# Hand-fetched gather rows: byte-addressed row copies with precomputed on-chip offsets, a new hand tile, batch and row widths

A Trainium2 kernel in raw Bass, reviewed for correctness before it was run.

## The reference

~~~python
import numpy as np
import jax
import jax.numpy as jnp
def _softmax(x, axis=-1):
    return jax.nn.softmax(x, axis=axis)
def _gelu(x):
    return jax.nn.gelu(x, approximate=True)
def _silu(x):
    return jax.nn.silu(x)
def _sigmoid(x):
    return jax.nn.sigmoid(x)
def _layernorm(x, axis=-1, eps=1e-05):
    m = jnp.mean(x, axis=axis, keepdims=True)
    v = jnp.var(x, axis=axis, keepdims=True)
    return (x - m) / jnp.sqrt(v + eps)
def _scatter_add(tgt, idx, src, axis=0):
    return tgt.at[idx].add(src)
def _segment_sum(src, seg, n):
    return jax.ops.segment_sum(src, seg, n)
kernel_name = 'mk_gnn_resnorm_d2_gnn_r8_042810'
def setup_inputs(seed: int=0):
    np.random.seed(seed)
    _w = jnp.asarray
    def _rec_inputs():
        import jax
        import jax.numpy as jnp
        _gk = jax.random.key(seed)
        x = -0.0001006 + 1 * jax.random.normal(jax.random.fold_in(_gk, 1), (12500, 96), jnp.float32)
        _s = jax.random.randint(jax.random.fold_in(_gk, 2), (200000,), 0, 12500, jnp.int32)
        _d = jax.random.randint(jax.random.fold_in(_gk, 3), (200000,), 0, 12500, jnp.int32)
        _loop = jnp.arange(12500, dtype=jnp.int32)
        src = jnp.concatenate([_s, _d, _loop])
        dst = jnp.concatenate([_d, _s, _loop])
        _o = jnp.argsort(dst, stable=True)
        src = src[_o]
        dst = dst[_o]
        edge_attr_4 = 0.000714719 + 1.00021 * jax.random.normal(jax.random.fold_in(_gk, 11), (412500, 4), jnp.float32)
        edge_weight1 = 0.000614103 + 0.999867 * jax.random.normal(jax.random.fold_in(_gk, 13), (412500, 1), jnp.float32)
        return (x, src, dst, edge_attr_4, edge_weight1)
    x, src, dst, edge_attr_4, edge_weight1 = _rec_inputs()
    def _L0_gnn_setup():
        import jax, jax.numpy as jnp
        import numpy as np
        N = 6250
        E = 100000
        C = 96
        def _lin_params(key, fan_in, fan_out):
            k1, k2 = jax.random.split(key)
            bound = 1.0 / np.sqrt(fan_in)
            W = jax.random.uniform(k1, (fan_in, fan_out), minval=-bound, maxval=bound, dtype=jnp.float32)
            b = jax.random.uniform(k2, (fan_out,), minval=-bound, maxval=bound, dtype=jnp.float32)
            return (W, b)
        def _gine_conv(x, src, dst, e, W1, b1, W2, b2):
            msg = jax.nn.relu(x[src] + e)
            agg = jax.ops.segment_sum(msg, dst, num_segments=x.shape[0])
            h = x + agg
            h = jax.nn.relu(h @ W1 + b1)
            h = jax.nn.relu(h @ W2 + b2)
            return h
        key = jax.random.key(seed)
        ks = jax.random.split(key, 10)
        x = jax.random.normal(ks[0], (N, C), dtype=jnp.float32)
        edge_index = jax.random.randint(ks[1], (2, E), 0, N, dtype=jnp.int64)
        edge_attr = jax.random.normal(ks[2], (E, 1), dtype=jnp.float32)
        W_l0, b_l0 = _lin_params(ks[3], 1, C)
        W_l1, b_l1 = _lin_params(ks[4], C, C)
        W00, b00 = _lin_params(ks[5], C, C)
        W01, b01 = _lin_params(ks[6], C, C)
        W10, b10 = _lin_params(ks[7], C, C)
        W11, b11 = _lin_params(ks[8], C, C)
        return {'x': x, 'edge_index': edge_index, 'edge_attr': edge_attr, 'W_l0': W_l0, 'b_l0': b_l0, 'W_l1': W_l1, 'b_l1': b_l1, 'W00': W00, 'b00': b00, 'W01': W01, 'b01': b01, 'W10': W10, 'b10': b10, 'W11': W11, 'b11': b11}
    _L0_gnn_all = _L0_gnn_setup()
    _L0_gnn_in = {k: v for k, v in _L0_gnn_all.items() if k in ('W_l0', 'b_l0', 'W_l1', 'b_l1', 'W00', 'b00', 'W01', 'b01', 'W10', 'b10', 'W11', 'b11')}
    del _L0_gnn_all
    def _L1_gnn_setup():
        import jax, jax.numpy as jnp
        import numpy as np
        EPS = 1e-05
        def _mlp(h, W, b, gamma, beta):
            h = jax.nn.relu(h @ W + b)
            mu = jnp.mean(h, axis=0)
            var = jnp.mean(jnp.square(h - mu), axis=0)
            return gamma * (h - mu) * jax.lax.rsqrt(var + EPS) + beta
        key = jax.random.key(seed)
        ks = jax.random.split(key, 10)
        N, E, C_in, C_out, E_dim = (6250, 100000, 96, 96, 4)
        x = jax.random.normal(ks[0], (N, C_in), dtype=jnp.float32)
        edge_index = jax.random.randint(ks[1], (2, E), 0, N, dtype=jnp.int64)
        edge_attr = jax.random.normal(ks[2], (E, E_dim), dtype=jnp.float32)
        s = lambda fan_in: 1.0 / np.sqrt(fan_in)
        W_node = jax.random.uniform(ks[3], (C_in, C_out), jnp.float32, -s(C_in), s(C_in))
        b_node = jnp.zeros((C_out,), jnp.float32)
        g_node = jnp.ones((C_out,), jnp.float32)
        beta_node = jnp.zeros((C_out,), jnp.float32)
        W_edge = jax.random.uniform(ks[4], (E_dim, C_out), jnp.float32, -s(E_dim), s(E_dim))
        b_edge = jnp.zeros((C_out,), jnp.float32)
        g_edge = jnp.ones((C_out,), jnp.float32)
        beta_edge = jnp.zeros((C_out,), jnp.float32)
        M_in = 2 * C_in + C_out
        W_msg = jax.random.uniform(ks[5], (M_in, C_out), jnp.float32, -s(M_in), s(M_in))
        b_msg = jnp.zeros((C_out,), jnp.float32)
        g_msg = jnp.ones((C_out,), jnp.float32)
        beta_msg = jnp.zeros((C_out,), jnp.float32)
        return dict(x=x, edge_index=edge_index, edge_attr=edge_attr, W_node=W_node, b_node=b_node, g_node=g_node, beta_node=beta_node, W_edge=W_edge, b_edge=b_edge, g_edge=g_edge, beta_edge=beta_edge, W_msg=W_msg, b_msg=b_msg, g_msg=g_msg, beta_msg=beta_msg)
    _L1_gnn_all = _L1_gnn_setup()
    _L1_gnn_in = {k: v for k, v in _L1_gnn_all.items() if k in ('W_node', 'b_node', 'g_node', 'beta_node', 'W_edge', 'b_edge', 'g_edge', 'beta_edge', 'W_msg', 'b_msg', 'g_msg', 'beta_msg')}
    del _L1_gnn_all
    return {'x': x, 'src': src, 'dst': dst, 'edge_attr_4': edge_attr_4, 'edge_weight1': edge_weight1, 'L0_gnn_W_l0': _L0_gnn_in['W_l0'], 'L0_gnn_b_l0': _L0_gnn_in['b_l0'], 'L0_gnn_W_l1': _L0_gnn_in['W_l1'], 'L0_gnn_b_l1': _L0_gnn_in['b_l1'], 'L0_gnn_W00': _L0_gnn_in['W00'], 'L0_gnn_b00': _L0_gnn_in['b00'], 'L0_gnn_W01': _L0_gnn_in['W01'], 'L0_gnn_b01': _L0_gnn_in['b01'], 'L0_gnn_W10': _L0_gnn_in['W10'], 'L0_gnn_b10': _L0_gnn_in['b10'], 'L0_gnn_W11': _L0_gnn_in['W11'], 'L0_gnn_b11': _L0_gnn_in['b11'], 'L1_gnn_W_node': _L1_gnn_in['W_node'], 'L1_gnn_b_node': _L1_gnn_in['b_node'], 'L1_gnn_g_node': _L1_gnn_in['g_node'], 'L1_gnn_beta_node': _L1_gnn_in['beta_node'], 'L1_gnn_W_edge': _L1_gnn_in['W_edge'], 'L1_gnn_b_edge': _L1_gnn_in['b_edge'], 'L1_gnn_g_edge': _L1_gnn_in['g_edge'], 'L1_gnn_beta_edge': _L1_gnn_in['beta_edge'], 'L1_gnn_W_msg': _L1_gnn_in['W_msg'], 'L1_gnn_b_msg': _L1_gnn_in['b_msg'], 'L1_gnn_g_msg': _L1_gnn_in['g_msg'], 'L1_gnn_beta_msg': _L1_gnn_in['beta_msg']}
def reference(x, src, dst, edge_attr_4, edge_weight1, L0_gnn_W_l0, L0_gnn_b_l0, L0_gnn_W_l1, L0_gnn_b_l1, L0_gnn_W00, L0_gnn_b00, L0_gnn_W01, L0_gnn_b01, L0_gnn_W10, L0_gnn_b10, L0_gnn_W11, L0_gnn_b11, L1_gnn_W_node, L1_gnn_b_node, L1_gnn_g_node, L1_gnn_beta_node, L1_gnn_W_edge, L1_gnn_b_edge, L1_gnn_g_edge, L1_gnn_beta_edge, L1_gnn_W_msg, L1_gnn_b_msg, L1_gnn_g_msg, L1_gnn_beta_msg):
    import jax
    import jax.numpy as jnp
    def _L0_gnn_ref(x, edge_index, edge_attr, W_l0, b_l0, W_l1, b_l1, W00, b00, W01, b01, W10, b10, W11, b11):
        import jax, jax.numpy as jnp
        import numpy as np
        N = 6250
        E = 100000
        C = 96
        def _lin_params(key, fan_in, fan_out):
            k1, k2 = jax.random.split(key)
            bound = 1.0 / np.sqrt(fan_in)
            W = jax.random.uniform(k1, (fan_in, fan_out), minval=-bound, maxval=bound, dtype=jnp.float32)
            b = jax.random.uniform(k2, (fan_out,), minval=-bound, maxval=bound, dtype=jnp.float32)
            return (W, b)
        def _gine_conv(x, src, dst, e, W1, b1, W2, b2):
            msg = jax.nn.relu(x[src] + e)
            agg = jax.ops.segment_sum(msg, dst, num_segments=x.shape[0])
            h = x + agg
            h = jax.nn.relu(h @ W1 + b1)
            h = jax.nn.relu(h @ W2 + b2)
            return h
        src, dst = (edge_index[0], edge_index[1])
        e = jax.nn.relu(edge_attr @ W_l0 + b_l0) @ W_l1 + b_l1
        h = _gine_conv(x, src, dst, e, W00, b00, W01, b01)
        h = jax.nn.relu(h)
        h = _gine_conv(h, src, dst, e, W10, b10, W11, b11)
        h = jax.nn.relu(h)
        return h
    def _L1_gnn_ref(x, edge_index, edge_attr, W_node, b_node, g_node, beta_node, W_edge, b_edge, g_edge, beta_edge, W_msg, b_msg, g_msg, beta_msg):
        import jax, jax.numpy as jnp
        import numpy as np
        EPS = 1e-05
        def _mlp(h, W, b, gamma, beta):
            h = jax.nn.relu(h @ W + b)
            mu = jnp.mean(h, axis=0)
            var = jnp.mean(jnp.square(h - mu), axis=0)
            return gamma * (h - mu) * jax.lax.rsqrt(var + EPS) + beta
        node_feat = _mlp(x, W_node, b_node, g_node, beta_node)
        edge_feat = _mlp(edge_attr, W_edge, b_edge, g_edge, beta_edge)
        row, col = (edge_index[0], edge_index[1])
        message = jnp.concatenate([x[row], x[col], edge_feat], axis=1)
        message = _mlp(message, W_msg, b_msg, g_msg, beta_msg)
        agg = jax.ops.segment_sum(message, col, num_segments=node_feat.shape[0])
        return agg + node_feat
    edge_index = jnp.stack([src, dst])
    x = _layernorm(x + _L0_gnn_ref(x, edge_index, edge_weight1, L0_gnn_W_l0, L0_gnn_b_l0, L0_gnn_W_l1, L0_gnn_b_l1, L0_gnn_W00, L0_gnn_b00, L0_gnn_W01, L0_gnn_b01, L0_gnn_W10, L0_gnn_b10, L0_gnn_W11, L0_gnn_b11), axis=-1)
    x = _layernorm(x + _L1_gnn_ref(x, edge_index, edge_attr_4, L1_gnn_W_node, L1_gnn_b_node, L1_gnn_g_node, L1_gnn_beta_node, L1_gnn_W_edge, L1_gnn_b_edge, L1_gnn_g_edge, L1_gnn_beta_edge, L1_gnn_W_msg, L1_gnn_b_msg, L1_gnn_g_msg, L1_gnn_beta_msg), axis=-1)
    return x
_drawn_inputs = setup_inputs
def setup_inputs(seed=0):
    import zlib
    import numpy as np
    out = dict(_drawn_inputs(seed))
    spreads = {'L1_gnn_b_node': (0.0, 0.1),
     'L1_gnn_g_node': (1.0, 0.6),
     'L1_gnn_beta_node': (0.0, 0.633),
     'L1_gnn_b_edge': (0.0, 0.1),
     'L1_gnn_g_edge': (1.0, 0.2),
     'L1_gnn_beta_edge': (0.0, 0.1),
     'L1_gnn_b_msg': (0.0, 0.1),
     'L1_gnn_g_msg': (1.0, 0.2),
     'L1_gnn_beta_msg': (0.0, 0.1)}
    factors = {'L0_gnn_b00': 3.708, 'L0_gnn_b10': 8.0, 'L0_gnn_b11': 8.0}
    for name, (base, spread) in spreads.items():
        noise = np.random.default_rng([zlib.crc32(name.encode()), seed]).standard_normal(out[name].shape)
        drawn = base * np.exp(spread * noise) if base else spread * noise
        out[name] = jnp.asarray(drawn.astype(out[name].dtype))
    for name, factor in factors.items():
        out[name] = (out[name] * factor).astype(out[name].dtype)
    return out
~~~

## The kernel before

This version passed the check below.

Parts that the change does not touch are left out, as marked.

~~~python
from contextlib import ExitStack
import concourse.bass as bass
from concourse import mybir
F32 = mybir.dt.float32
BF16 = mybir.dt.bfloat16
I32 = mybir.dt.int32
ALU = mybir.AluOpType
ACT = mybir.ActivationFunctionType
AX_X = mybir.AxisListType.X
P = 128
T = 26
W = 112
R = 32
CH = 4
CHUNKS = [(t, min(CH, T - t)) for t in range(0, T, CH)]
NC_ = len(CHUNKS)
V = 4
U = 2
LEAD = 2
EARLY = 2
NB = 4
Q = V * NC_
QH = U * NC_
NODE_TILES = 2
UN = 10
EPS = 1e-5
def slabs_of(edges):
    return -(-edges // (T * P * V)) * V
def inner_steps(n, npad, slabs):
    halves, step = slabs // U, NODE_TILES * P
    steps = min((n * (halves - 1) // halves - P) // step, npad // step, halves - 1)
    return max(steps // (V // U) * (V // U), 0)
GROUPS = [(c, c) for c in range(NC_)]
BATCH = 8
HAND = [(V - 1, 15, ((1, 0, 48), (2, 48, 88), (3, 88, 128)))]
HAND_OF = {"conv0": 1, "conv1": 1, "last": 1}
def hand_rows(tiles, j):
    return [(HAND[h], h, lo, hi) for h in range(tiles) for at, lo, hi in HAND[h][2] if at == j]
def group_tiles(g):
    first, last = GROUPS[g]
    return CHUNKS[first][0], sum(CHUNKS[last])
def pool_tiles(tiles, j, g):
    by_hand = [t for slab, t, _ in HAND[:tiles] if slab == j]
    return [t for t in range(*group_tiles(g)) if t not in by_hand]
def need(eng, sem, count):
    if not isinstance(count, int) or count > 0:
        eng.wait_ge(sem, count)
def opening(k):
    return isinstance(k, int) and k == 0
def repeat(eng, n, body):
# ... lines 51 to 60 left out
class Marks:
    def __init__(self, sem, *names):
        self.sem, self.names = sem, names
    def of(self, ins):
        ins.then_inc(self.sem, 1)
    def wait(self, eng, name, i):
        eng.wait_ge(self.sem, len(self.names) * i + self.names.index(name) + 1)
def staged(eng, iters, width, plan, ahead=None, start=None, side=()):
    parts = V // U
    half = width // parts
# ... lines 71 to 98 left out
def gnn_kernel(nc, a, out):
    NPAD, C = a["x_rows"].shape
    N = a["nodes"]
    E = a["edges"]
    S = slabs_of(E)
    ITERS = S // V
    STEP = NODE_TILES * P
    STEPS = NPAD // STEP
    TILES = NPAD // P
    EPAD = S * T * P
    C1 = C + 1
    D = a["ea_nat"].shape[0]
    KW = a["w_hid0"].shape[0]
    KE = a["w_hid1"].shape[0]
    HEADS = S * NC_
    COLS = EPAD // P
    PAIRS = V // U
    FIRST = ITERS - inner_steps(N, NPAD, S) // PAIRS
    PIECE = COLS // ITERS
    assert STEPS % UN == 0 and COLS % ITERS == 0 and S <= P and N < NPAD and C + R <= P
    ctx = ExitStack()
    with ctx:
        def sb(name, shape, dt=F32, where=ctx):
            return where.enter_context(nc.sbuf_tensor(name, shape, dt))
        stage = [0]
        def pools(where, **banks):
            stage[0] += 1
            return {n: [where.enter_context(nc.psum_tensor(f"ps{stage[0]}_{n}{i}", [P, 512], F32)) for i in range(k)]
                    for n, k in banks.items()}
        class Sems(dict):
            def __init__(self, where, block):
                self.block = block
                where.callback(self.clear)
            def __missing__(self, n):
                self[n] = nc.alloc_semaphore(f"{self.block}_{n}")
# ... lines 134 to 165 left out
        w_fin = sb("w_fin", [C + 2, C])
        node_g = sb("node_g", [P, C])
        node_b = sb("node_b", [P, C])
        is_node = sb("is_node", [P, TILES])
        sumsq = sb("sumsq", [P, C])
        slab_mv = sb("slab_mv", [C, S * 2])
        tmp = sb("tmp", [P, 16])
        lift = sb("lift", [C, C + 2])
        slab_sum = sb("slab_sum", [C, S])
        h1_rows = nc.dram_tensor("h1_rows", (NPAD, C), F32, kind="Internal").ap()
        p_rows = nc.dram_tensor("p_rows", (NPAD, C), F32, kind="Internal").ap()
        q_rows = nc.dram_tensor("q_rows", (NPAD, C), F32, kind="Internal").ap()
        w_parts = nc.dram_tensor("w_parts", (4, EPAD), BF16, kind="Internal").ap()
        ea_parts = nc.dram_tensor("ea_parts", (3 * D + 1, EPAD), BF16, kind="Internal").ap()
        nf_rows = nc.dram_tensor("nf_rows", (NPAD, C), F32, kind="Internal").ap()
        w_hid0_rows = nc.dram_tensor("w_hid0_rows", (KW, C), BF16, kind="Internal").ap()
        near = nc.dram_tensor("near", (S, T * P), BF16, kind="Internal").ap()
        early_idx = [sb(f"early_idx{j}", [P, T], I32) for j in range(V)]
        early_got = [sb(f"early_got{j}", [P, T * C]) for j in range(EARLY)]
        next_pass = {p: {f"idx{j}": nc.alloc_semaphore(f"{p}_idx{j}") for j in range(V)} for p in ("last", "conv1")}
        early = {n: nc.alloc_semaphore(f"early_{n}") for j in range(EARLY) for n in (f"got{j}{g}" for g in range(len(GROUPS)))}
        early |= {n: nc.alloc_semaphore(f"early_{n}") for n in ("const", "cols", "nearout", *(f"idx{j}" for j in range(V)))}
        consts = [(ident, a["ident"]), (node_row, a["node_row"]), (first, a["first"]), (is_node, a["is_node"]),
                  (w_e0, a["w_e0"]),
                  (w_msg_e, a["w_msg_e"]), (b_msg, a["b_msg"]), (gb_edge, a["gb_edge"]),
                  (gb_msg, a["gb_msg"]), (w_wide, a["w_wide"]),
                  (gb_node, a["gb_node"].to_broadcast([P, 2 * C]))]
        for l in range(2):
            for i in range(2):
                consts += [(w_conv[l][i], a[f"w_conv{l}_{i}"]), (b_conv[l][i], a[f"b_conv{l}_{i}"])]
        def load_slab_idx(sp, to, slab, sem):
            sp.dma_start(to[:], a["src_t"][bass.ds(slab, 1)].rearrange("s p t -> (s p) t")).then_inc(sem, 16)
        def gather(gp, table, to, index, t, sem):
            gp.indirect_dma_start(to[:, t * C:(t + 1) * C], None, table, bass.IndirectOffsetOnAxis(index[:, t:t + 1], 0)).then_inc(sem, 16)
        def chain(eng, sem):
            count = [0]
            def go(ins):
                count[0] += 1
                ins.then_inc(sem, 1)
                return count[0]
            def done():
                eng.wait_ge(sem, count[0])
            return go, done
        def split(go, done, v, x, parts):
# ... lines 210 to 215 left out
        class Preparation:
            def __init__(self, where):
                self.dst_i = sb("dst_i", [P, S * T], I32, where)
                self.dst_n = sb("dst_n", [S, T * P], I32, where)
                self.near_f = sb("near_f", [S, T * P], F32, where)
                self.inside = sb("inside", [P, T * P], BF16, where)
                self.heads = sb("heads", [1, HEADS], I32, where)
                self.heads_s = sb("heads_s", [S, NC_], I32, where)
                self.head_s = sb("head_s", [S, NC_], F32, where)
                self.head_f = sb("head_f", [1, HEADS], F32, where)
                self.base_f = sb("base_f", [1, S], F32, where)
                self.due = sb("due", [1, S], F32, where)
                self.ahead = sb("ahead", [1, S], F32, where)
                self.near_b = sb("near_b", [S, T * P], BF16, where)
            def gathers(self, gp, s):
                for j in range(EARLY):
                    gp.wait_ge(early[f"idx{j}"], 16)
                    for g in range(len(GROUPS)):
                        for t in range(*group_tiles(g)):
                            gather(gp, a["x_rows"], early_got[j], early_idx[j], t, early[f"got{j}{g}"])
            def loads(self, sp, s):
                dst_i, dst_n, heads, heads_s, due = self.dst_i, self.dst_n, self.heads, self.heads_s, self.due
                for j in range(V):
                    load_slab_idx(sp, early_idx[j], j, early[f"idx{j}"])
                sp.dma_start(heads[:], a["heads"]).then_inc(s["set_heads"], 16)
                sp.dma_start(heads_s[:], a["heads_s"]).then_inc(s["set_heads"], 16)
                sp.dma_start(due[:], a["due"]).then_inc(s["set_heads"], 16)
                sp.dma_start(dst_i[:], a["dst_t"]).then_inc(s["set_dst"], 16)
                sp.dma_start(dst_n[:], a["dst_n"]).then_inc(s["set_near"], 16)
            def store_near(self, sp, s):
                near_b = self.near_b
                sp.wait_ge(s["set_near"], 32)
                sp.dma_start(near, near_b[:]).then_inc(early["nearout"], 16)
            def load_ones(self, act, s):
                act.dma_start(w_parts[3:4, :], a["is_edge"]).then_inc(s["set_ones"], 16)
                act.dma_start(ea_parts[3 * D:3 * D + 1, :], a["is_edge"]).then_inc(s["set_ones"], 16)
            def load_cols(self, act, s):
                act.wait_ge(s["set_dst"], 16)
                act.wait_ge(s["set_near"], 32)
                act.dma_start(sums[0:C, :], a["x_cols"]).then_inc(early["cols"], 16)
            def products(self, pe, s, base_bank, count_bank):
                base_f = self.base_f
                pe.wait_ge(s["set_base"], 1)
# ... lines 259 to 314 left out
                go(v.tensor_copy(fits[:], tmp[0:1, 2:3]))
                go(v.memset(sums[C:C + 2, :], 1.0))
                done()
                v.drain().then_inc(s["set_fits"], 1)
        def edge_pass(name, table, y=None, split_edges=False, stats=False, last=False):
            K = KE + 1 if last else KW
            HC = C + R if last else C
            M = C1 if last else C
            HANDS = HAND_OF[name]
            with ExitStack() as st:
                if split_edges:
                    w_f = sb(f"{name}_w_f", [P, COLS], F32, st)
                    w_p = [sb(f"{name}_w_p{i}", [P, COLS], BF16, st) for i in range(3)]
                    e_f = sb(f"{name}_e_f", [P, D * PIECE], F32, st)
                    e_p = sb(f"{name}_e_p", [P, 3 * D * PIECE], BF16, st)
                    hid_f = [sb(f"hid_f{i}", [k, C], F32, st) for i, k in enumerate((KW, KE))]
                    pick = [sb(f"pick{i}", [k, 3], F32, st) for i, k in enumerate((KW, KE))]
                    hid_p = [sb(f"hid_p{i}", [KE, C], BF16, st) for i in range(3)]
                    hid_t = sb("hid_t", [KE, C], F32, st)
                    tail_f = sb("tail_f", [KE + 1, R], F32, st)
                    hid_loads = [(hid_f[0], a["w_hid0"]), (hid_f[1], a["w_hid1"]), (pick[0], a["pick0"]),
                                 (pick[1], a["pick1"]), (tail_f, a["tail"])]
                    with ExitStack() as place:
                        prep = Preparation(place)
                idx = early_idx
                got = early_got + [sb(f"{name}_got{j}", [P, T * C], F32, st) for j in range(EARLY, V)]
                AT = 64 if stats else 0
                row = [sb(f"{name}_row{r}", [AT + K, T * P], BF16, st) for r in range(U)]
                hid = [sb(f"{name}_hid{i}", [P, CH * P], F32, st) for i in range(2)]
                msg = [sb(f"{name}_msg{i}", [P, CH * C], F32, st) for i in range(2)] if last else None
                part = [sb(f"{name}_part{i}", [P, 3 * CH * C1], BF16, st) for i in range(NB)]
                folded = sb(f"{name}_folded", [W, C1], F32, st)
                hot = [sb(f"{name}_hot{i}", [P, CH * P], BF16, st) for i in range(2)]
                dst = sb(f"{name}_dst", [P, T], F32, st)
                off = sb(f"{name}_off", [P, CH], F32, st)
# ... lines 350 to 359 left out
                WIDE, TW = 2 * NODE_TILES * C, 2 * NODE_TILES
# ... lines 361 to 376 left out
                if not last:
                    z = sb(f"{name}_z", [C1, STEP], F32, st)
                    END = STEPS - inner_steps(N, NPAD, S)
# ... lines 380 to 408 left out
                NEAR = 3
                def left(k, q):
                    return Q * k + q - 1
                def turn(k, j):
                    return PAIRS * k + j // U
                def load_rows(sp, r, slab):
                    src, n = (ea_parts, 3 * D + 1) if last else (w_parts, 4)
                    at = bass.ds(slab * (T * P), T * P)
                    for i in range(3):
                        sp.dma_start(row[r][AT + i * n:AT + (i + 1) * n, :], src[:, at]).then_inc(s[f"row{r}"], 16)
                    if last:
                        sp.dma_start(row[r][KE:KE + 1, :], near[bass.ds(slab, 1), :]).then_inc(s[f"row{r}"], 16)
                    if stats:
                        for i in range(3):
                            n = 3 * D + 1
                            sp.dma_start(srow[r][i * n:(i + 1) * n, :], ea_parts[:, at]).then_inc(s[f"srow{r}"], 16)
                ROWS = 16 * (4 if last else 3)
                def load_idx(sp, j, slab):
                    load_slab_idx(sp, idx[j], slab, s[f"idx{j}"])
                def load_hand(sp, h, k):
                    sp.dma_start(hand_i[h][:], a["hand"][:, bass.ds((k * len(HAND) + h) * P, P)]).then_inc(s[f"hand_idx{h}"], 16)
                def fetch_rows(sp, k, j, final):
                    for (slab, t, _), h, lo, hi in hand_rows(HANDS, j):
                        sp.wait_ge(s[f"hand_idx{h}"], 16 * (k + 1))
                        sp.nop(nofuse=True)
                        if not opening(k):
                            sp.wait_ge(s["add"], Q * (k - 1) + NC_ * slab + t // CH + 1)
                        sp.nop(nofuse=True)
                        for at in range(lo, hi, BATCH):
                            _, nodes = nc.values_load_multi_w_load_instructions(
                                hand_i[h][0:1, at:at + BATCH], engines=(mybir.EngineType.SP,), min_val=0, max_val=NPAD - 1,
                                skip_runtime_bounds_check_because="src names rows of the table, and the padding its last one")
                            for p, node in zip(range(at, at + BATCH), nodes):
                                sp.dma_start(got[slab][p:p + 1, t * C:(t + 1) * C], table[bass.ds(node, 1), :]).then_inc(s[f"hand{h}"], 16)
                        if hi == P and not final:
                            load_hand(sp, h, k + 1)
                w_hid = w_hid1 if last else w_hid0_at if stats else w_hid0
                def hidden(pe, r, q, n):
                    t0, nt = CHUNKS[q % NC_]
                    need(pe, s["rhid"], n)
                    if last:
                        need(pe, s["hot_t"], n)
                    pe.matmul(ps["hid"][0][0:HC, 0:nt * P], w_hid[:], row[r][AT:AT + K, t0 * P:(t0 + nt) * P],
# ... lines 452 to 505 left out
                def square_message(act, q, b, n, sq_free):
# ... lines 507 to 509 left out
                    act.activation(tiles_of(sq[b], nt, C), tiles_of(msg[b], nt, C), ACT.Square).then_inc(s["sq"], 1)
                def batch_statistics(v, slab, q, b, n):
                    nt = CHUNKS[q % NC_][1]
                    c = q % NC_
# ... lines 514 to 517 left out
                    if c == NC_ - 1:
# ... lines 519 to 521 left out
                        v.bn_aggr(mv1[:], parts[:]).then_inc(s["flush"], 1)
                        v.wait_ge(s["flush"], slab + 1)
                        v.tensor_copy(slab_mv[:, bass.ds(slab * 2, 2)], mv1[:]).then_inc(s["keep"], 1)
                def add_gathered(v, j, q, b, n):
                    t0, nt = CHUNKS[q % NC_]
                    v.wait_ge(s["pre"], n + 1)
                    at = ps["pre"][b][:, 0:nt * C]
                    v.tensor_tensor(at, at, got[j][:, t0 * C:(t0 + nt) * C], ALU.add).then_inc(s["add"], 1)
                def add_squares(v, q, b, n):
                    nt = CHUNKS[q % NC_][1]
# ... lines 532 to 534 left out
                def prepare(v):
# ... lines 536 to 560 left out
                    if split_edges:
# ... lines 562 to 567 left out
                        go(v.memset(w_hid1[:], 0.0))
                        v.wait_ge(s["hf"], 16 * len(hid_loads))
                        for x, m, to in ((hid_f[0], pick[0], w_hid0[:]), (hid_f[1], pick[1], w_hid1[0:KE, 0:C])):
                            K = x.shape[0]
# ... lines 572 to 577 left out
                            go(v.scalar_tensor_tensor(out=to, in0=hid_p[2][0:K, :], scalar=m[:, 2:3], in1=hid_t[0:K, :],
                                                      op0=ALU.mult, op1=ALU.add))
                            done()
                        go(v.tensor_copy(w_hid1[:, C:C + R], tail_f[:]))
                        v.wait_ge(s["const"], 16 * len(consts))
                        v.wait_ge(s["wp2"], len(cuts))
                        go(v.tensor_copy(iota, node_row[:]))
                        done()
                        v.wait_ge(s["cols"], 16)
                    v.drain().then_inc(s["init"], 1)
                    v.sem_inc(s["step"], 1)
                    v.sem_inc(s["n_out"], 1)
                def fold_edges(v):
                    go, done = chain(v, s["fold"])
                    mv3 = slab_mv[:].rearrange("p (s m) -> p m s", m=2)
                    go(v.tensor_tensor(slab_sq[:], mv3[:, 0, :], mv3[:, 0, :], ALU.mult))
                    done()
                    go(v.tensor_tensor(slab_sq[:], slab_sq[:], mv3[:, 1, :], ALU.add))
                    done()
# ... lines 597 to 632 left out
                START = max(1, ITERS - STEPS // PAIRS) if last else FIRST
# ... lines 634 to 641 left out
                def node_y(i):
                    return y[:, bass.ds(i * (NODE_TILES * C), NODE_TILES * C)]
                def store_rows(act, i, table, tile):
                    act.dma_start(table[node_cols(i), :].rearrange("(t p) c -> p t c", p=P),
                                  tile.rearrange("p (t c) -> p t c", c=C)).then_inc(s["n_out"], 16)
# ... lines 647 to 798 left out
                ENDS = range(0 if last else END // 2)
# ... lines 800 to 876 left out
                def vector_end(v):
# ... lines 878 to 896 left out
                    for w in ENDS:
# ... lines 898 to 900 left out
                        v.scalar_tensor_tensor(out=shift_end[w][:], in0=mv_end[w][:].rearrange("p (t m) -> p m t", m=2)[:, 0, :],
                                               scalar=-1.0, in1=rstd_end[w][:], op0=ALU.mult, op1=ALU.mult).then_inc(s["e_norm"], 1)
                        v.wait_ge(s["e_norm"], 2 * w + 2)
                        for t in range(TW):
                            v.tensor_scalar(xs_end[w][:, t * C:(t + 1) * C], end_y(w)[:, t * C:(t + 1) * C], rstd_end[w][:, t:t + 1],
                                            shift_end[w][:, t:t + 1], ALU.mult, ALU.add).then_inc(s["e_x"], 1)
                    for w in ENDS:
                        v.wait_ge(s["e_nf"], w + 1)
                        for t in range(TW):
                            tile = end_at(w) // P + t
                            v.tensor_scalar(nf_end[w][:, t * C:(t + 1) * C], one[w][:, t * C:(t + 1) * C], 0.0, is_node[:, tile:tile + 1],
                                            ALU.max, ALU.mult).then_inc(s["e_rf"], 1)
                    add_end(v, nf_end, acc[0], s["e_rf"], TW, s["e_acc0"])
                    add_end(v, sq_end, acc[1], s["e_sq"], 1, s["e_acc1"])
                def add_end(eng, x, to, ready, each, sem):
                    n = 0
                    for w in ENDS:
                        eng.wait_ge(ready, each * (w + 1))
                        for h in range(2):
                            need(eng, sem, n)
                            eng.tensor_tensor(to[:], to[:], x[w][:, h * NODE_TILES * C:(h + 1) * NODE_TILES * C],
                                              ALU.add).then_inc(sem, 1)
                            n += 1
                    eng.wait_ge(sem, n)
                def sync_end(sp):
                    if split_edges:
                        for w in ENDS:
                            sp.wait_ge(s["e_rows"], w + 1)
                            sp.dma_start(end_rows(h1_rows, w, TW), rows_of(rows_end[w], TW)).then_inc(s["e_out"], 16)
                        sp.wait_ge(s["e_out"], 16 * len(ENDS))
                        sp.wait_ge(s["n_out"], 16 * (STEPS - END) + 1)
                        return
                    sp.dma_start(p_rows[NPAD - 1:NPAD, :], none[:]).then_inc(s["pad"], 16)
                    for w in ENDS:
                        sp.wait_ge(s["e_rows"], 2 * (w + 1))
                        full = TW - (1 if w == len(ENDS) - 1 else 0)
                        sp.dma_start(end_rows(p_rows, w, full), rows_of(rows_end[w], full)).then_inc(s["e_out"], 16)
                        if full < TW:
                            sp.dma_start(p_rows[NPAD - P:NPAD - 1, :], rows_end[w][0:P - 1, full * C:TW * C]).then_inc(s["e_out"], 16)
                    for w in ENDS:
                        sp.wait_ge(s["e_rf"], TW * (w + 1))
                        sp.dma_start(end_rows(nf_rows, w, TW), rows_of(nf_end[w], TW)).then_inc(s["e_out"], 16)
                    sp.wait_ge(s["e_out"], 16 * (3 * len(ENDS) + 1))
                    sp.wait_ge(s["pad"], 16)
                    sp.wait_ge(s["n_out"], 48 * (STEPS - END) + 1)
                def gpsimd_end(gp):
                    if stats:
                        gp.wait_ge(s["e_a"], len(ENDS))
                        gp.memset(sums[0:C, NPAD - END * STEP:NPAD], 0.0).then_inc(s["e_clear"], 1)
                        gp.wait_ge(s["e_clear"], 1)
                def end_steps(eng):
# ... lines 952 to 956 left out
                def node_steps(eng, lo, summed):
# ... lines 958 to 966 left out
                    if eng is nc.tensor and not last:
                        for sem, count in summed:
                            eng.wait_ge(sem, count)
                        eng.nop(nofuse=True)
                    if stages and lo < STEPS:
# ... lines 972 to 974 left out
                def sync_windows(sp):
                    def free(sem, k, j):
                        if not opening(k) or j >= U:
                            sp.wait_ge(s[sem], Q * k + NC_ * (j - U + 1))
                            sp.nop(nofuse=True)
                    def landed(k, j):
                        for g in range(len(GROUPS)):
                            sp.wait_ge(s[f"got{j}{g}"], 16 * len(pool_tiles(HANDS, j, g)) * k)
                            sp.nop(nofuse=True)
                    def slab_idx(k, j):
# ... lines 985 to 996 left out
                    def slab_rows(k, j):
# ... lines 998 to 1002 left out
                        if last:
                            free("pre", k, j)
                            _, firsts = nc.values_load_multi_w_load_instructions(
                                head_i[0:1, bass.ds((k * V + j) * NC_, NC_)], engines=(mybir.EngineType.SP,), min_val=0, max_val=N - R,
                                skip_runtime_bounds_check_because="head_i is clamped where it is made")
                            for c, h in enumerate(firsts):
                                sp.dma_start(w_q[r][C:C + R, c * C:(c + 1) * C], q_rows[bass.ds(h, R), :]).then_inc(s[f"q{r}"], 16)
                    if not split_edges:
                        for j in range(V - LEAD, V):
                            load_idx(sp, j, j)
                    for h in range(HANDS):
                        load_hand(sp, h, 0)
                    def body(k, late, final=False):
                        if split_edges:
                            load_piece(sp, k)
                            if opening(k):
                                sp.wait_ge(s["wout"], 48)
                        for j in range(V):
                            if late and last and j % U == 0:
                                load_features(sp, (k - START) * PAIRS + j // U)
                            next_idx(k, j, final)
                            slab_rows(k, j)
                            fetch_rows(sp, k, j, final)
                        if split_edges:
                            store_parts(sp, k)
                    phases(sp, ITERS - 1, START, body)
                    body(ITERS - 1, 2, final=True)
                    if split_edges:
                        sp.wait_ge(s["init"], 1)
                        sp.dma_start(w_hid0_rows, w_hid0[:]).then_inc(s["whid"], 16)
                        sp.wait_ge(s["whid"], 16)
                        sp.wait_ge(s["eout"], 48 * ITERS)
                def load_piece(sp, k):
                    if not opening(k):
                        sp.wait_ge(s["estep"], k)
                        sp.nop(nofuse=True)
                    sp.dma_start(e_f[:].rearrange("p (d i) -> p d i", d=D),
                                 a["ea_nat"][:, :, bass.ds(k * PIECE, PIECE)].rearrange("d p i -> p d i")).then_inc(s["ef"], 16)
                def store_parts(sp, k):
                    sp.wait_ge(s["estep"], k + 1)
# ... lines 1043 to 1064 left out
                def gpsimd_windows(gp):
                    def close(k, q, i):
# ... lines 1067 to 1072 left out
                        if not opening(k) or count > 0:
                            gp.wait_ge(s[sem], count)
                            gp.nop(nofuse=True)
                    def body(k, near=False):
                        for j in range(V):
                            for g, (_, end) in enumerate(GROUPS):
                                if not opening(k):
                                    gp.wait_ge(s["add"], Q * (k - 1) + NC_ * j + end + 1)
                                if g == 0:
                                    gp.wait_ge(s[f"idx{j}"], 16 * (k + 1))
# ... lines 1083 to 1213 left out
                NW = TILES
# ... lines 1215 to 1291 left out
                def vector_general(v):
                    if split_edges:
                        repeat(v, ITERS, lambda k: split_piece(v, k))
                    def body(k):
# ... lines 1296 to 1299 left out
                        if last:
                            v.tensor_scalar(q_idx[:], dst[:], 0.0, None, ALU.max).then_inc(s["qidx"], 1)
                        for c, (t0, nt) in enumerate(CHUNKS):
                            n = k * NC_ + c
# ... lines 1304 to 1310 left out
                            if last:
                                if c == 0:
                                    v.wait_ge(s["qgot"], 16 * T * (k + 1))
                                at = got[0][:, t0 * C:(t0 + nt) * C]
                                v.tensor_tensor(at, at, got[1][:, t0 * C:(t0 + nt) * C], ALU.add).then_inc(s["qadd"], 1)
                                v.wait_ge(s["qadd"], 2 * n + 1)
                                at3 = at.rearrange("p (t c) -> p t c", c=C)
                                v.tensor_tensor(at3, at3, c_all[:].unsqueeze(1).to_broadcast([P, nt, C]), ALU.add).then_inc(s["qadd"], 1)
                                v.wait_ge(s["qadd"], 2 * n + 2)
                            add_gathered(v, 0, c, 0, n)
# ... lines 1321 to 1334 left out
                            if last:
                                add_squares(v, c, 0, n)
                        v.drain().then_inc(s["slab"], 1)
                    repeat(v, S, body)
                    if last:
                        v.tensor_reduce(slab_sum[:, 0:1], sums[0:C, :], AX_X, ALU.add).then_inc(s["ssum"], 1)
                        v.wait_ge(s["ssum"], 1)
                def both(eng, windows, general):
# ... lines 1343 to 1345 left out
                    def in_general():
# ... lines 1347 to 1351 left out
                        if stats and eng is nc.sync:
                            eng.dma_start(p_rows[NPAD - 1:NPAD, :], none[:]).then_inc(s["pad"], 16)
                            eng.wait_ge(s["pad"], 16)
                    flag = eng.value_load(fits[:], min_val=0, max_val=1)
# ... lines 1356 to 1366 left out
                def _(sp):
                    if split_edges:
                        prep.loads(sp, s)
                        sp.dma_start(w_f[:], a["w_nat"].rearrange("o p i -> (o p) i")).then_inc(s["wf"], 16)
                        for to, src in hid_loads:
                            sp.dma_start(to[:], src).then_inc(s["hf"], 16)
                        prep.store_near(sp, s)
                        for to, src in consts:
                            sp.dma_start(to[:], src).then_inc(s["const"], 16)
                        sp.wait_ge(s["nearout"], 16)
                        sp.wait_ge(s["set_fits"], 1)
                        sp.nop(nofuse=True)
                    if stats:
                        sp.dma_start(y[:], a["x_tiles"]).then_inc(s["x"], 16)
                        sp.dma_start(w_hid0_at, w_hid0_rows).then_inc(s["whid"], 16)
                        sp.wait_ge(s["whid"], 16)
                        sp.nop(nofuse=True)
                    both(sp, sync_windows, sync_general)
                @block.gpsimd
# ... lines 1386 to 1407 left out
                def _(act):
                    if split_edges:
# ... lines 1410 to 1415 left out
                        act.wait_ge(s["set_ones"], 32)
                        act.wait_ge(s["wx"], len(cuts))
                        for i in (1, 2):
                            for c, (bank, at) in enumerate(cuts):
                                act.wait_ge(s[f"wrest{i - 1}"], c + 1)
                                act.copy(w_p[i][:, at], bank).then_inc(s[f"wp{i}"], 1)
                        for i in range(3):
                            act.wait_ge(s[f"wp{i}"], len(cuts))
                            act.dma_start(w_parts[i:i + 1, :].rearrange("o (p i) -> (o p) i", p=P), w_p[i][:]).then_inc(s["wout"], 16)
                    if last:
# ... lines 1426 to 1456 left out
        def finish(y):
            BANK, BANKS, TURN = 5, 4, 10
            ON_POOL, LAST_POOL, LAST_DVE = 5, 3, 3
            GS, PAIRS_OF = TILES // BANK, TURN // BANK
            HS = TILES // TURN
            assert TILES % TURN == 0 and BANK * C <= 512
            with ExitStack() as st:
# ... lines 1464 to 1524 left out
                def _(v):
# ... lines 1526 to 1538 left out
                    def scales(h):
# ... lines 1540 to 1542 left out
                        v.scalar_tensor_tensor(out=turn_of(shift, h), in0=moment(h, 0), scalar=-1.0, in1=turn_of(rstd, h),
                                               op0=ALU.mult, op1=ALU.mult).then_inc(s["shift"], 1)
                    def normalize_last(h):
                        v.wait_ge(s["shift"], h + 1)
                        for t in shares(h)[1]:
                            v.tensor_scalar(tile(t), tile(t), rstd[:, t:t + 1], shift[:, t:t + 1],
                                            ALU.mult, ALU.add).then_inc(s["dve_n"], 1)
                    go, done = chain(v, s["dve"])
                    go(v.tensor_reduce(tmp[0:C, 8:9], slab_sum[:], AX_X, ALU.add))
# ... lines 1552 to 1576 left out
                def _(sp):
                    for h in range(HS):
                        sp.wait_ge(s["n"], sum(len(shares(i)[0]) for i in range(h + 1)))
                        sp.wait_ge(s["pool"], sum(len(shares(i)[2]) for i in range(h + 1)))
                        if h == HS - 1:
                            sp.wait_ge(s["dve_n"], LAST_DVE)
# ... lines 1583 to 1590 left out
def kernel(x, src, dst, edge_attr_4, edge_weight1, **w):
# ... lines 1592 to 1594 left out
    N, C = x.shape
    E = src.shape[0]
    S = slabs_of(E)
    EPAD = S * T * P
    NPAD = -(-N // (UN * NODE_TILES * P)) * UN * NODE_TILES * P
# ... lines 1600 to 1607 left out
    def parts_of(W, b):
        return np.tile(np.concatenate([W, W, W, b]), (3, 1))
    D = edge_attr_4.shape[1]
# ... lines 1611 to 1617 left out
    tail[3 * D] = -np.arange(R)
    tail[-1] = 1
    W_msg = np.asarray(w["L1_gnn_W_msg"])
    zero = np.zeros((1, C), f32)
    arrays = {
        "x_rows": rows,
        "x_tiles": rows.reshape(-1, P, C).transpose(1, 0, 2).reshape(P, -1),
        "x_cols": rows.T,
        "src_t": src_p.transpose(0, 2, 1),
        "hand": np.stack([src_p[slab::V, t] for slab, t, _ in HAND], axis=1).reshape(1, -1),
        "dst_t": dst_p.transpose(2, 0, 1).reshape(P, S * T),
        "dst_n": dst_p.reshape(S, T * P),
        "heads": heads.reshape(1, -1),
        "heads_s": heads,
        "due": due,
        "w_nat": padded(edge_weight1, EPAD, 0).reshape(1, P, -1),
        "ea_nat": padded(edge_attr_4, EPAD, 0).T.reshape(D, P, -1),
        "is_edge": (np.arange(EPAD) < E).astype(mybir.dt.np(BF16)).reshape(1, -1),
        "ident": np.eye(P, dtype=f32),
        "node_row": np.tile(np.arange(P, dtype=f32), (P, 1)),
        "is_node": (np.arange(NPAD) < N).astype(f32).reshape(-1, P).T,
        "first": np.tile(np.arange(0, NPAD, P, dtype=f32), (P, 1)),
# ... lines 1640 to 1659 left out
    aps = {n: nc.dram_tensor(n, v.shape, mybir.dt.from_np(v.dtype), kind="ExternalInput").ap() for n, v in arrays.items()}
    out = nc.dram_tensor("out", (NPAD, C), F32, kind="ExternalOutput").ap()
# ... lines 1662 to 1665 left out
~~~

## The change

The tile of each trip that the sync engine fetches row by row moves to the last tile of the fourth slab, in batches of 16. Node numbers are read from `src_t` once, multiplied by the row size in bytes on the vector engine, and kept in the DRAM tensor `hand_at`, so each row copy can use a loaded register directly as its byte offset. The copies become byte copies whose length is chosen per pass (384, 389 or 388), with two spare floats at the end of the `got` tiles and one spare row at the end of `h1_rows` and `p_rows` to take the surplus. The host-made `hand` input disappears.

~~~diff
--- before.py
+++ after.py
@@ -3,8 +3,9 @@
 from concourse import mybir
 F32 = mybir.dt.float32
 BF16 = mybir.dt.bfloat16
 I32 = mybir.dt.int32
+U8 = mybir.dt.uint8
 ALU = mybir.AluOpType
 ACT = mybir.ActivationFunctionType
 AX_X = mybir.AxisListType.X
 P = 128
@@ -30,11 +31,13 @@
     halves, step = slabs // U, NODE_TILES * P
     steps = min((n * (halves - 1) // halves - P) // step, npad // step, halves - 1)
     return max(steps // (V // U) * (V // U), 0)
 GROUPS = [(c, c) for c in range(NC_)]
-BATCH = 8
-HAND = [(V - 1, 15, ((1, 0, 48), (2, 48, 88), (3, 88, 128)))]
+BATCH = 16
+HAND = [(V - 1, T - 1, ((1, 0, 48), (2, 48, 96), (3, 96, P)))]
 HAND_OF = {"conv0": 1, "conv1": 1, "last": 1}
+ROW_BYTES = {"conv0": 384, "conv1": 389, "last": 388}
+SPARE = 2
 def hand_rows(tiles, j):
     return [(HAND[h], h, lo, hi) for h in range(tiles) for at, lo, hi in HAND[h][2] if at == j]
 def group_tiles(g):
     first, last = GROUPS[g]
@@ -171,10 +174,12 @@
         slab_mv = sb("slab_mv", [C, S * 2])
         tmp = sb("tmp", [P, 16])
         lift = sb("lift", [C, C + 2])
         slab_sum = sb("slab_sum", [C, S])
-        h1_rows = nc.dram_tensor("h1_rows", (NPAD, C), F32, kind="Internal").ap()
-        p_rows = nc.dram_tensor("p_rows", (NPAD, C), F32, kind="Internal").ap()
+        h1_all = nc.dram_tensor("h1_rows", (NPAD + 1, C), F32, kind="Internal").ap()
+        p_all = nc.dram_tensor("p_rows", (NPAD + 1, C), F32, kind="Internal").ap()
+        h1_rows, p_rows = h1_all[0:NPAD, :], p_all[0:NPAD, :]
+        hand_at = nc.dram_tensor("hand_at", (len(HAND), ITERS * P), I32, kind="Internal").ap()
         q_rows = nc.dram_tensor("q_rows", (NPAD, C), F32, kind="Internal").ap()
         w_parts = nc.dram_tensor("w_parts", (4, EPAD), BF16, kind="Internal").ap()
         ea_parts = nc.dram_tensor("ea_parts", (3 * D + 1, EPAD), BF16, kind="Internal").ap()
         nf_rows = nc.dram_tensor("nf_rows", (NPAD, C), F32, kind="Internal").ap()
@@ -183,8 +188,9 @@
         early_idx = [sb(f"early_idx{j}", [P, T], I32) for j in range(V)]
         early_got = [sb(f"early_got{j}", [P, T * C]) for j in range(EARLY)]
         next_pass = {p: {f"idx{j}": nc.alloc_semaphore(f"{p}_idx{j}") for j in range(V)} for p in ("last", "conv1")}
         early = {n: nc.alloc_semaphore(f"early_{n}") for j in range(EARLY) for n in (f"got{j}{g}" for g in range(len(GROUPS)))}
+        early["handin"] = nc.alloc_semaphore("early_handin")
         early |= {n: nc.alloc_semaphore(f"early_{n}") for n in ("const", "cols", "nearout", *(f"idx{j}" for j in range(V)))}
         consts = [(ident, a["ident"]), (node_row, a["node_row"]), (first, a["first"]), (is_node, a["is_node"]),
                   (w_e0, a["w_e0"]),
                   (w_msg_e, a["w_msg_e"]), (b_msg, a["b_msg"]), (gb_edge, a["gb_edge"]),
@@ -226,8 +232,9 @@
                 self.base_f = sb("base_f", [1, S], F32, where)
                 self.due = sb("due", [1, S], F32, where)
                 self.ahead = sb("ahead", [1, S], F32, where)
                 self.near_b = sb("near_b", [S, T * P], BF16, where)
+                self.hand_n = [sb(f"hand_n{h}", [ITERS, P], I32, where) for h in range(len(HAND))]
             def gathers(self, gp, s):
                 for j in range(EARLY):
                     gp.wait_ge(early[f"idx{j}"], 16)
                     for g in range(len(GROUPS)):
@@ -245,8 +252,16 @@
             def store_near(self, sp, s):
                 near_b = self.near_b
                 sp.wait_ge(s["set_near"], 32)
                 sp.dma_start(near, near_b[:]).then_inc(early["nearout"], 16)
+            def load_hand_nodes(self, sp):
+                for n, (slab, t, _) in zip(self.hand_n, HAND):
+                    src = a["src_t"].rearrange("(k v) p t -> k v p t", v=V)[:, slab, :, t:t + 1]
+                    sp.dma_start(n[:].rearrange("k (p i) -> k p i", i=1), src, allow_slow_non_contiguous=True).then_inc(early["handin"], 16)
+            def hand_places(self, v, sem):
+                v.wait_ge(early["handin"], 16 * len(HAND))
+                for n in self.hand_n:
+                    v.tensor_scalar(n[:], n[:], float(4 * C), None, ALU.mult).then_inc(sem, 1)
             def load_ones(self, act, s):
                 act.dma_start(w_parts[3:4, :], a["is_edge"]).then_inc(s["set_ones"], 16)
                 act.dma_start(ea_parts[3 * D:3 * D + 1, :], a["is_edge"]).then_inc(s["set_ones"], 16)
             def load_cols(self, act, s):
@@ -320,8 +335,11 @@
             K = KE + 1 if last else KW
             HC = C + R if last else C
             M = C1 if last else C
             HANDS = HAND_OF[name]
+            wide_table = p_all if last else h1_all if stats else table
+            bytes_of = wide_table.rearrange("n c -> (n c)").bitcast(U8)
+            ROW_B = ROW_BYTES[name]
             with ExitStack() as st:
                 if split_edges:
                     w_f = sb(f"{name}_w_f", [P, COLS], F32, st)
                     w_p = [sb(f"{name}_w_p{i}", [P, COLS], BF16, st) for i in range(3)]
@@ -336,9 +354,9 @@
                                  (pick[1], a["pick1"]), (tail_f, a["tail"])]
                     with ExitStack() as place:
                         prep = Preparation(place)
                 idx = early_idx
-                got = early_got + [sb(f"{name}_got{j}", [P, T * C], F32, st) for j in range(EARLY, V)]
+                got = early_got + [sb(f"{name}_got{j}", [P, T * C + SPARE], F32, st) for j in range(EARLY, V)]
                 AT = 64 if stats else 0
                 row = [sb(f"{name}_row{r}", [AT + K, T * P], BF16, st) for r in range(U)]
                 hid = [sb(f"{name}_hid{i}", [P, CH * P], F32, st) for i in range(2)]
                 msg = [sb(f"{name}_msg{i}", [P, CH * C], F32, st) for i in range(2)] if last else None
@@ -425,22 +443,30 @@
                 ROWS = 16 * (4 if last else 3)
                 def load_idx(sp, j, slab):
                     load_slab_idx(sp, idx[j], slab, s[f"idx{j}"])
                 def load_hand(sp, h, k):
-                    sp.dma_start(hand_i[h][:], a["hand"][:, bass.ds((k * len(HAND) + h) * P, P)]).then_inc(s[f"hand_idx{h}"], 16)
+                    sp.dma_start(hand_i[h][:], hand_at[h:h + 1, bass.ds(k * P, P)]).then_inc(s[f"hand_idx{h}"], 16)
+                def store_hand_places(sp):
+                    sp.wait_ge(s["hand_made"], len(HAND))
+                    for h, n in enumerate(prep.hand_n):
+                        sp.dma_start(hand_at[h:h + 1, :].rearrange("o (k p) -> (o k) p", p=P), n[:]).then_inc(s["hand_kept"], 16)
+                    sp.wait_ge(s["hand_kept"], 16 * len(HAND))
                 def fetch_rows(sp, k, j, final):
                     for (slab, t, _), h, lo, hi in hand_rows(HANDS, j):
                         sp.wait_ge(s[f"hand_idx{h}"], 16 * (k + 1))
                         sp.nop(nofuse=True)
                         if not opening(k):
                             sp.wait_ge(s["add"], Q * (k - 1) + NC_ * slab + t // CH + 1)
                         sp.nop(nofuse=True)
+                        to = got[slab][:].bitcast(U8)
                         for at in range(lo, hi, BATCH):
-                            _, nodes = nc.values_load_multi_w_load_instructions(
-                                hand_i[h][0:1, at:at + BATCH], engines=(mybir.EngineType.SP,), min_val=0, max_val=NPAD - 1,
+                            end = min(at + BATCH, hi)
+                            _, places = nc.values_load_multi_w_load_instructions(
+                                hand_i[h][0:1, at:end], engines=(mybir.EngineType.SP,), min_val=0, max_val=4 * C * (NPAD - 1),
                                 skip_runtime_bounds_check_because="src names rows of the table, and the padding its last one")
-                            for p, node in zip(range(at, at + BATCH), nodes):
-                                sp.dma_start(got[slab][p:p + 1, t * C:(t + 1) * C], table[bass.ds(node, 1), :]).then_inc(s[f"hand{h}"], 16)
+                            for p, place in zip(range(at, end), places):
+                                sp.dma_start(to[p:p + 1, 4 * t * C:4 * t * C + ROW_B],
+                                             bytes_of[bass.ds(place, ROW_B)].unsqueeze(0)).then_inc(s[f"hand{h}"], 16)
                         if hi == P and not final:
                             load_hand(sp, h, k + 1)
                 w_hid = w_hid1 if last else w_hid0_at if stats else w_hid0
                 def hidden(pe, r, q, n):
@@ -583,8 +609,9 @@
                         v.wait_ge(s["wp2"], len(cuts))
                         go(v.tensor_copy(iota, node_row[:]))
                         done()
                         v.wait_ge(s["cols"], 16)
+                        prep.hand_places(v, s["hand_made"])
                     v.drain().then_inc(s["init"], 1)
                     v.sem_inc(s["step"], 1)
                     v.sem_inc(s["n_out"], 1)
                 def fold_edges(v):
@@ -1009,10 +1036,10 @@
                                 sp.dma_start(w_q[r][C:C + R, c * C:(c + 1) * C], q_rows[bass.ds(h, R), :]).then_inc(s[f"q{r}"], 16)
                     if not split_edges:
                         for j in range(V - LEAD, V):
                             load_idx(sp, j, j)
-                    for h in range(HANDS):
-                        load_hand(sp, h, 0)
+                        for h in range(HANDS):
+                            load_hand(sp, h, 0)
                     def body(k, late, final=False):
                         if split_edges:
                             load_piece(sp, k)
                             if opening(k):
@@ -1021,8 +1048,12 @@
                             if late and last and j % U == 0:
                                 load_features(sp, (k - START) * PAIRS + j // U)
                             next_idx(k, j, final)
                             slab_rows(k, j)
+                            if split_edges and opening(k) and j == 0:
+                                store_hand_places(sp)
+                                for h in range(HANDS):
+                                    load_hand(sp, h, 0)
                             fetch_rows(sp, k, j, final)
                         if split_edges:
                             store_parts(sp, k)
                     phases(sp, ITERS - 1, START, body)
@@ -1372,8 +1403,9 @@
                             sp.dma_start(to[:], src).then_inc(s["hf"], 16)
                         prep.store_near(sp, s)
                         for to, src in consts:
                             sp.dma_start(to[:], src).then_inc(s["const"], 16)
+                        prep.load_hand_nodes(sp)
                         sp.wait_ge(s["nearout"], 16)
                         sp.wait_ge(s["set_fits"], 1)
                         sp.nop(nofuse=True)
                     if stats:
@@ -1623,9 +1655,8 @@
         "x_rows": rows,
         "x_tiles": rows.reshape(-1, P, C).transpose(1, 0, 2).reshape(P, -1),
         "x_cols": rows.T,
         "src_t": src_p.transpose(0, 2, 1),
-        "hand": np.stack([src_p[slab::V, t] for slab, t, _ in HAND], axis=1).reshape(1, -1),
         "dst_t": dst_p.transpose(2, 0, 1).reshape(P, S * T),
         "dst_n": dst_p.reshape(S, T * P),
         "heads": heads.reshape(1, -1),
         "heads_s": heads,
~~~

## The check

The check is the build for the chip, then a run in the instruction-level simulator with its race detector on. The run must end, and the outputs must be finite and agree with the reference within bounds. The ways it can end:

A. it passes
B. a data race: two accesses to the same memory (SBUF, PSUM or DRAM) that nothing orders, a PSUM bank conflict among them
C. a semaphore race: a wait that different increments can meet, or an increment or clear that is not ordered with a wait and can change what the wait sees
D. deadlock or hang: instructions wait on each other for ever, whether the build finds the cycle, the simulator stops, or the run times out
E. NaN or inf turns up in an output or on the way
F. wrong values: finite, but they differ from the reference by more than the check allows
G. a read of memory that was never written or still holds another tile's data, or an access out of bounds
H. the build refuses the kernel: no space, an operand or instruction that the hardware rules do not allow, or a check of the builder such as low-precision accumulation
I. the chip stops the program with an error

## The review, before the run

Sizes: S = 124, ITERS = 31, NC_ = 7, Q = 28, NPAD = 12800, C = 96, row = 384 bytes.

**Lifetime of `hand_n` (least trusted).** `prep = Preparation(place)` leaves `place` at once, so the addresses of `hand_n` are free for tensors allocated later in conv0. It now stays live into `body(0)`, until `store_hand_places` has waited for `hand_kept`. By then `slab_rows(0, 0)` has loaded `row[0]`, the pool engine may be filling `got[2]` and `got[3]`, and PE, ACT and DVE may have started.
- `hand_n` is last in `Preparation`. Summing the sizes before it (12896 + 13312 + 13312 + 6656 + heads and small tensors + 6656) puts it near byte 61,330 from the base, on partitions 0–30.
- The tensors used early in conv0 follow from the same base: `got` 19,984, `row` to 33,296, `hid` to 37,392, `part` to 46,704, `folded` and `hot` to about 49,140, `off` to about 49,260.
- Anything that reaches 61,330 would come after `off`, with the node-step buffers. Node steps start at FIRST = 8, and the end buffers are used later still.
- Those writes follow row loads that SP issues after the `hand_kept` wait, so they are ordered. Some allocations and `prepare` memsets are not shown, so a residue of doubt stays.

**The new chain.** The load increments `handin` by 16, and DVE waits for 16. The in-place multiply increments `hand_made`, and SP waits for 1. The store increments `hand_kept`, and SP waits for 16 before `load_hand`. Each wait has a single source. `load_hand_nodes` is issued before SP's first new wait, and `prepare` needs nothing SP issues later, so there is no cycle. Later passes read `hand_at` after this.

**Reuse of `got[3]`, tile 25.** t // CH = 6, so the wait is 28(k−1) + 21 + 6 + 1 = 28k: every add of the previous trip. SP waits at j = 1, after `slab_rows(k, 0)` and `slab_rows(k, 1)`. The previous trip needs nothing that SP issues later, so no deadlock appears.

**Coverage.** 0–48, 48–96 and 96–128 in batches of 16 give 3 + 3 + 2 batches and 128 rows, the same count per trip as before. `pool_tiles` drops tile 25 from group 6 and leaves tile 24, so its count stays nonzero.

**Bounds.** The destination ends at byte 9600 + 389 = 9989, inside 2498 × 4 = 9992. Slab 3 is at least EARLY, so it has the spare floats. The source ends at most at 384 × 12799 + 389 = 4,915,205, below 384 × 12801 = 4,915,584. In conv0 it ends exactly at the table's end.

**Unwritten bytes.** The last hand tile is all padding (172 padding edges), so conv1 and last read 5 or 4 bytes of row NPAD, which nothing writes. They are moved as `U8` into the spare columns. The visible adds stop at `(t0 + nt) * C`, so they reach no result. Surplus bytes from other rows were written in the previous pass and are ordered with the row itself.

**Numerics and layout.** The largest product is 12799 × 384 = 4,914,816, below 2^24. The VectorE page of the Trainium skill says integer operands go through fp32 and are exact in that range. `(k v) p t` at `[:, slab, :, t:t+1]` gives the same nodes as the removed `src_p[slab::V, t]`. The 31-partition load makes 3,968 four-byte runs on one DMA engine, far below the 65,535 limit in the skill's DMA page.

**Build.** Sixteen live registers per batch, 16 more bytes per partition for the spare floats, 512 for `hand_n` and three more semaphores are small costs. A hidden rearrange of a whole `got` tile would now fail, but no visible use rearranges a whole tile.

Chances: A 0.70, B 0.10, C 0.02, D 0.03, E 0.02, F 0.03, G 0.04, H 0.05, I 0.01.

Forecast: A

## The result

The version read memory that it had not written, or went out of bounds.

~~~text
RuntimeError: Attempt to read data for DRAM tensor h1_rows accessed memory that's partially uninitialized
~~~

## The repair

A later version passed the same check. Against the failing version:

~~~diff
--- before.py
+++ after.py
@@ -443,19 +443,21 @@
                 ROWS = 16 * (4 if last else 3)
                 def load_idx(sp, j, slab):
                     load_slab_idx(sp, idx[j], slab, s[f"idx{j}"])
                 def load_hand(sp, h, k):
                     sp.dma_start(hand_i[h][:], hand_at[h:h + 1, bass.ds(k * P, P)]).then_inc(s[f"hand_idx{h}"], 16)
                 def store_hand_places(sp):
                     sp.wait_ge(s["hand_made"], len(HAND))
                     for h, n in enumerate(prep.hand_n):
                         sp.dma_start(hand_at[h:h + 1, :].rearrange("o (k p) -> (o k) p", p=P), n[:]).then_inc(s["hand_kept"], 16)
-                    sp.wait_ge(s["hand_kept"], 16 * len(HAND))
+                    for x in (h1_all, p_all):
+                        sp.dma_start(x[NPAD:NPAD + 1, :], ones[0:1, 0:C]).then_inc(s["hand_kept"], 16)
+                    sp.wait_ge(s["hand_kept"], 16 * (len(HAND) + 2))
                 def fetch_rows(sp, k, j, final):
                     for (slab, t, _), h, lo, hi in hand_rows(HANDS, j):
                         sp.wait_ge(s[f"hand_idx{h}"], 16 * (k + 1))
                         sp.nop(nofuse=True)
                         if not opening(k):
                             sp.wait_ge(s["add"], Q * (k - 1) + NC_ * slab + t // CH + 1)
                         sp.nop(nofuse=True)
                         to = got[slab][:].bitcast(U8)
                         for at in range(lo, hi, BATCH):
~~~

## Why

**The fault.** The change widens the hand-fetched copies of conv1 and last and allocates a source row for the surplus, but nothing writes that row.

`ROW_BYTES = {"conv0": 384, "conv1": 389, "last": 388}` gives the length of each byte copy. A row holds 96 floats, or 384 bytes, so conv1 reads 5 bytes of the following row and last reads 4. The tensors grow to `(NPAD + 1, C)` so that these reads stay in bounds. The names used by every visible store are slices that stop before the new row: `h1_rows, p_rows = h1_all[0:NPAD, :], p_all[0:NPAD, :]`. Row `NPAD` = 12800 therefore has a place but no writer.

**When it is touched.** A hand copy reaches row 12800 only when its node is 12799. The kernel's `skip_runtime_bounds_check_because` string says which edges name that node: "src names rows of the table, and the padding its last one".

- `EPAD` is 124 × 26 × 128 = 412,672 against 412,500 edges, so the last 172 entries are padding.
- The change also moves the hand tile to `T - 1` of slab `V - 1`. In the last trip, k = 30, that is tile 25 of slab 123. In row-major order it covers entries 412,544 to 412,671, all of them padding. The lines that fill `src_p` are left out, but `dst_p.reshape(S, T*P)` fits this order.
- The copy starts at byte 12799 × 384 = 4,914,816 and ends at 4,915,205. Row 12800 starts at 4,915,200. So 384 bytes are written and 5 are not, which matches "partially uninitialized" on `h1_rows`.

conv0 copies exactly 384 bytes, so it cannot trip. conv1 is the first pass with a surplus, and its table is the tensor named in the message. Real edges name nodes below 12,500, so their surplus falls in rows below 12,800.

**The repair.** The lines that remove the fault are `for x in (h1_all, p_all):` and `sp.dma_start(x[NPAD:NPAD + 1, :], ones[0:1, 0:C])`. They write the spare row of both tensors. The wait becomes `16 * (len(HAND) + 2)` = 48, which is one store of places plus two spare rows. SP makes that wait before its first hand copy of conv0, and SP also issues the copies of the later passes, so the writes have landed before any surplus is read.

The repair writes no other row and the check then passes. That pins the unwritten bytes to row `NPAD`. It also shows that `hand_n`, the multiply by 384 and the batches of 16 were not what stopped the run, since the repair leaves them as they are. The repair keeps the move of the hand tile too, but that move is part of how the row is reached: in the same order the old tile 15 of slab 123 covers entries 411,264 to 411,391, all real edges, so no hand copy there would name node 12799.

**Cure or silence.** The read becomes a defined one. The values do not matter to the result. The surplus lands at bytes 9984 to 9988 of a `got` row, inside the `SPARE` columns, and every visible read of a `got` tile stops at `(t0 + nt) * C`.

**Not settled.** If only `h1_all` were filled, last should stop on `p_rows` in the same way, by 4 bytes of row 12800; not run. What the lengths 389 and 388 gain in time is not shown, nor where `ones` is filled.

## On a chip

Probably only the checker objects: the spare row is allocated, so the copy stays in bounds, and the stray bytes are moved as `U8` into spare columns that no visible line reads. This rests on the code shown; no chip run is shown.

## The review in hindsight

The review found the exact bytes and then let them go. It wrote that "conv1 and last read 5 or 4 bytes of row NPAD, which nothing writes", and closed the point with "The visible adds stop at `(t0 + nt) * C`, so they reach no result." That step answers whether the output is spoiled, which is cases E and F. Case G includes a DMA read of memory that was never written, as here, whatever becomes of its bytes. The review in effect treated a DMA read of unwritten DRAM as harmless if its bytes are never used, and left G at 0.04.

The code held all that was needed: the copy is the read, its source range is `bytes_of[bass.ds(place, ROW_B)]`, and every visible store goes through slices ending at `NPAD`. The review's own bounds line had the end at 4,915,205 while the written part ends at 4,915,200. The bounds check was made against the allocation, 4,915,584, and should have been repeated against the written extent.

It gave its least trust to the lifetime of `hand_n`. The repaired version keeps that arrangement and passes.

## What to carry to other kernels

When a copy is made longer than its data, check the source twice at the largest index: once against the allocation and once against the bytes that some instruction writes. A spare row that is only allocated keeps the access in bounds, but the simulator still stops at the read, even if the bytes land where nothing uses them. Look at padding entries first, since they may name the last row, as they do here, and so reach the spare. Once a reviewer has found an unwritten read, the fact that its value is unused does not close the question.
